# A change to a kernel

A Trainium2 kernel in raw Bass. Each change is traced through the code before it is run; then its result is given, and at the end why.

## The inputs

From the reference program:

~~~python
kernel_name = 'mk_macaron_d1_jaxref_r8_aeec90'
_drawn_inputs = setup_inputs
def setup_inputs(seed: int=0):
    np.random.seed(seed)
    _w = jnp.asarray
    def _L0_attn_setup():
        import jax, jax.numpy as jnp
        import numpy as np
        B, L, D, P = (4, 512, 128, 32)
        EPS = 1e-08
        def _feature_map(x):
            return jax.nn.elu(x) + 1.0
        key = jax.random.key(seed)
        kx, kq, kk, kv, kp = jax.random.split(key, 5)
        x = jax.random.normal(kx, (B, L, D), dtype=jnp.float32)
        scale = 1.0 / np.sqrt(D)
        Wq = jax.random.uniform(kq, (D, D), jnp.float32, -scale, scale)
        Wk = jax.random.uniform(kk, (D, D), jnp.float32, -scale, scale)
        Wv = jax.random.uniform(kv, (D, D), jnp.float32, -scale, scale)
        g = jax.random.normal(kp, (D, P), dtype=jnp.float32)
        proj, _ = jnp.linalg.qr(g, mode='reduced')
        return {'x': x, 'Wq': Wq, 'Wk': Wk, 'Wv': Wv, 'proj': proj}
    _L0_attn_in = _L0_attn_setup()
    def _L0_ffn_setup():
        import jax, jax.numpy as jnp
        import numpy as np
        D_MODEL = 128
        D_FF = 512
        N_EXPERTS = 4
        key = jax.random.key(seed)
        ks = jax.random.split(key, 8)
        s_in = 1.0 / np.sqrt(D_MODEL)
        s_ff = 1.0 / np.sqrt(D_FF)
        x = jax.random.normal(ks[0], (4, 256, D_MODEL), dtype=jnp.float32)
        W1 = jax.random.uniform(ks[1], (N_EXPERTS, D_MODEL, D_FF), jnp.float32, -s_in, s_in)
        b1 = jax.random.uniform(ks[2], (N_EXPERTS, D_FF), jnp.float32, -s_in, s_in)
        W2 = jax.random.uniform(ks[3], (N_EXPERTS, D_FF, D_MODEL), jnp.float32, -s_ff, s_ff)
        b2 = jax.random.uniform(ks[4], (N_EXPERTS, D_MODEL), jnp.float32, -s_ff, s_ff)
        Wg = jax.random.uniform(ks[5], (D_MODEL, N_EXPERTS), jnp.float32, -s_in, s_in)
        bg = jax.random.uniform(ks[6], (N_EXPERTS,), jnp.float32, -s_in, s_in)
        return {'x': x, 'W1': W1, 'b1': b1, 'W2': W2, 'b2': b2, 'Wg': Wg, 'bg': bg}
    _L0_ffn_in = _L0_ffn_setup()
    _d = {'L0_attn_x': _L0_attn_in['x'], 'L0_attn_Wq': _L0_attn_in['Wq'], 'L0_attn_Wk': _L0_attn_in['Wk'], 'L0_attn_Wv': _L0_attn_in['Wv'], 'L0_attn_proj': _L0_attn_in['proj'], 'L0_ffn_W1': _L0_ffn_in['W1'], 'L0_ffn_b1': _L0_ffn_in['b1'], 'L0_ffn_W2': _L0_ffn_in['W2'], 'L0_ffn_b2': _L0_ffn_in['b2'], 'L0_ffn_Wg': _L0_ffn_in['Wg'], 'L0_ffn_bg': _L0_ffn_in['bg']}
    _x0 = _d['L0_attn_x']
    _d['L0_attn_x'] = jax.random.normal(jax.random.fold_in(jax.random.key(seed), 1), (2, 2048, 128), dtype=_x0.dtype)
    del _x0
    return _d
def setup_inputs(seed=0):
    import zlib
    import numpy as np
    out = dict(_drawn_inputs(seed))
    spreads = {}
    factors = {}
    for name, (base, spread) in spreads.items():
        noise = np.random.default_rng([zlib.crc32(name.encode()), seed]).standard_normal(out[name].shape)
        drawn = base * np.exp(spread * noise) if base else spread * noise
        out[name] = jnp.asarray(drawn.astype(out[name].dtype))
    for name, factor in factors.items():
        out[name] = (out[name] * factor).astype(out[name].dtype)
    return out
~~~

## The kernel

This version passes the check below. Parts that the changes do not touch are left out, as marked.

~~~python
import concourse.bass as bass
from concourse import mybir
from contextlib import ExitStack
class Step:
    def __init__(self, j, k, turns16, bufs):
        self.j, self.k, self.turns16, self.bufs = j, k, turns16, bufs
    def plus(self, d):
        k = self.k + d
        return Step(self.j + d, k % self.bufs, self.turns16 + 16 * (k // self.bufs), self.bufs)
    def at_most(self, last):
        return not isinstance(self.j, int) or self.j <= last
def step_of(j, bufs):
    return Step(j, j % bufs, 16 * (j // bufs), bufs)
def run_steps(eng, head, loop_end, n, bufs, body, enter=None, before_loop=None):
    assert head % bufs == 0 and (loop_end - head) % bufs == 0
    shared = None
    for j in range(head):
        if enter and j % bufs == 0:
            shared = enter(j)
        body(step_of(j, bufs), shared)
    if before_loop:
        before_loop()
# ... lines 23 to 26 left out
    for j in range(loop_end, n):
        if enter and j % bufs == 0:
            shared = enter(j)
        body(step_of(j, bufs), shared)
def run_groups(eng, n, parts, before=None):
    most = max(lag for lag, _ in parts)
    loops = (n - 3) // 2
    def peeled(s):
        if before:
            before(s)
        for lag, body in parts:
            if 0 <= s - lag < n:
                body(step_of(s - lag, 2))
    for s in range(3):
        peeled(s)
    if before:
        before(3)
    with eng.Fori(3, 2 + 2 * loops, 2) as i:
        for u in range(2):
            st = Step(i + u, (1 + u) % 2, (i - 1) * 8 + 16 * ((1 + u) // 2), 2)
            for lag, body in parts:
                body(st.plus(-lag))
    for s in range(3 + 2 * loops, n + most):
        for lag, body in parts:
            if 0 <= s - lag < n:
                body(step_of(s - lag, 2))
class Stage:
    AHEAD = 2
    def __init__(self, sem):
        self.sem = sem
    def done(self, instruction):
        instruction.then_inc(self.sem, 1)
def need(eng, stage, j):
    if isinstance(j, int) and j < 0:
        return
    eng.wait_ge(stage.sem, j + 1 + Stage.AHEAD)
def build(nc, x, wq, wk, wv, proj, w1, b1, w2, b2, wg, bg, out):
    f32, bf16, i32 = mybir.dt.float32, mybir.dt.bfloat16, mybir.dt.int32
    ALU, ACT, AX = mybir.AluOpType, mybir.ActivationFunctionType, mybir.AxisListType
    P = 128
    B, L, D = x.shape
    TOKENS = B * L
    NE, _, F = w1.shape
    R = proj.shape[1]
    NC = F // P
    T0 = TOKENS // P
    T1 = T0 + NE - 1
    GS0, GS1 = 4, 5
    NG0, NG1 = T0 // GS0, T1 // GS1
    U = 4
    EW = F + NC
    EPS_LN, EPS_Z = 1e-5, 1e-8
    FAR = 2 * TOKENS
    BANK = 512
    assert D == P and T1 % GS1 == 0 and T0 % GS0 == 0 and B == 2 and B * R <= P
    x_rows = x.rearrange("b l d -> (b l) d").rearrange("(p t) d -> p t d", t=T0)
    out_rows = out.rearrange("b l d -> (b l) d")
    RW0, RW1 = 2 * D, 2 * D + 1
    rows0 = nc.dram_tensor("rows0", (TOKENS, RW0), f32, kind="Internal").ap()
    rows1 = nc.dram_tensor("rows1", (P * T1 + 1, RW1), f32, kind="Internal").ap()
    rows0_v = rows0.rearrange("(p t) c -> p t c", t=T0)
    rows1_v = rows1[0:P * T1, :].rearrange("(p t) c -> p t c", t=T1)
    with ExitStack() as ctx:
        def sb(name, shape, dt=f32):
            return ctx.enter_context(nc.sbuf_tensor(name, shape, dt))
        def pair(name, shape, dt=f32, n=2):
            return [sb(f"{name}{i}", shape, dt) for i in range(n)]
        def sem(name):
            return ctx.enter_context(nc.semaphore(name))
        def stages(prefix, names):
            return {n: Stage(sem(f"s_{prefix}_{n}")) for n in names.split()}
        W1 = sb("W1", [P, NE * EW])
        W2 = sb("W2", [P, NE * EW])
        B2 = sb("B2", [P, NE * EW])
        B1r = sb("B1r", [NE * NC, P])
        Wg = sb("Wg", [P, NE])
        Bg = sb("Bg", [P, NE])
        Wq = sb("Wq", [P, D])
        Wk = sb("Wk", [P, D])
        Wv = sb("Wv", [P, D])
        Pr = sb("Pr", [P, R])
        Wkq = sb("Wkq", [P, 2 * R])
# ... lines 109 to 117 left out
        lane_f = sb("lane_f", [P, T1])
# ... lines 119 to 124 left out
        X0 = sb("X0", [P, T0, D])
        X1 = sb("X1", [P, T1, D + 1])
        STATS = sb("STATS", [P, T1, 6])
        MR = sb("MR", [P, T1, 2])
        VE = sb("VE", [P, T1])
        QT = sb("QT", [B * R, T1 * P])
        DEN = sb("DEN", [P, T1])
        DENE = sb("DENE", [P, T1])
        Z = sb("Z", [P, T1])
        batch = sb("batch", [P, T1, B])
        xn = pair("xn", [P, GS1, D])
        XN = sb("XN", [P, T1, D])
        xnT = pair("xnT", [P, GS1 * P])
# ... lines 138 to 150 left out
        G = sb("G", [B * R, D])
        GT = sb("GT", [P, B * R])
        KV = sb("KV", [B * R, D])
# ... lines 154 to 156 left out
        AV = sb("AV", [P, T1, 3, T1], bf16)
        SL = sb("SL", [P, T1, P], bf16)
# ... lines 159 to 161 left out
        eq, pref, hot, hot2, where, where2, where3 = (
            sb(n, [P, NE, T1]) for n in ("eq", "pref", "hot", "hot2", "where", "where2", "where3"))
        top, first, filled, pos, posx, tile_f, gsum, ra, rb, rc, rd, empty = (
            sb(n, [P, T1]) for n in ("top", "first", "filled", "pos", "posx", "tile_f", "gsum", "ra", "rb", "rc", "rd",
                                     "empty"))
# ... lines 167 to 171 left out
        src = pair("src", [P, T1 + U], i32)
        g_in = pair("g_in", [P, RW1], n=U)
        g_idx = pair("g_idx", [P, 1], i32, n=U)
# ... lines 175 to 181 left out
        PA, PB, PC, PD = (ctx.enter_context(nc.psum_tensor(n, [P, 2 * BANK], f32)) for n in ("PA", "PB", "PC", "PD"))
        def bank(area, i, n):
            return area[:, BANK * i:BANK * i + n]
        PA_BANKS = [bank(PA, i, BANK) for i in range(2)]
        s_w = {n: sem("s_w_" + n) for n in ("w1", "w2", "b1", "b2", "wg", "bg", "wq", "wk", "wv", "pr")}
        HALF = T0 // 2
        s_xload = [sem(f"s_xload{i}") for i in range(2)]
        s_rows0x = sem("s_rows0x")
# ... lines 190 to 192 left out
        s_XN = [sem(f"s_XN{i}") for i in range(2)]
        s_padrow = sem("s_padrow")
        s_const = sem("s_const")
# ... lines 196 to 202 left out
        s_mid = sem("s_mid")
        s_midd = sem("s_midd")
        s_alone = {e.engine: sem(f"s_alone{n}")
                   for n, e in enumerate((nc.gpsimd, nc.vector, nc.tensor, nc.scalar, nc.sync))}
        s_rd = [sem(f"s_route_dve{f}") for f in range(2)]
        s_rp = [sem(f"s_route_pe{f}") for f in range(2)]
        l0 = stages("l0", "mr xn xT xTs mm lg")
        la = stages("la", "mr xn xT xTs mm kx feat km qm den gt qt qts")
        lb = stages("lb", "num x2 stat mean ve rstd nm nmr xn xT xTs mm lg")
        ffn = [stages(f"f{i}", "xT xTs w1e up hT res down out") for i in range(2)]
        s_idx = [sem(f"s_idx{i}") for i in range(2)]
        s_st = sem("s_st")
        s_gather = [[sem(f"s_gather{f}_{i}") for i in range(U)] for f in range(2)]
        s_scatter = [sem(f"s_scatter_{i}") for i in range(U)]
        block = ctx.enter_context(nc.Block())
        def alone(eng):
            eng.sem_inc(s_alone[eng.engine])
        def row(a, t, n=D):
            return a[:, bass.ds(t, 1), 0:n].rearrange("p a d -> p (a d)")
        def ln_variance(eng, f, piece, lo, hi):
            n = LN_STEPS * piece
            def did(i, wait=True):
                nonlocal n
                i.then_inc(s_ln[f], 1)
                n += 1
                if wait:
                    eng.wait_ge(s_ln[f], n)
# ... lines 230 to 237 left out
        LN_STEPS = 7
        def ln_rstd(eng, f, piece, gs, g0, g1):
            eng.wait_ge(s_ln[f], LN_STEPS * (piece + 1))
            for g in range(g0, g1):
                eng.tensor_tensor(MR[:, g * gs:(g + 1) * gs, 1], VE[:, g * gs:(g + 1) * gs], neghalf[:, 0:gs], ALU.pow)\
                   .then_inc(s_pow[f], 1)
        def ln_mr(eng, f, s, gs, st):
            eng.wait_ge(s_pow[f], st.j + 1)
            need(eng, s["xn"], st.j - 2)
            s["mr"].done(eng.tensor_copy(mr[st.k][:, 0:gs, :], MR[:, bass.ds(st.j * gs, gs), :]))
        def xn_free(eng, s, s_copied, st):
            need(eng, s["xT"], st.j - 2)
            if not (isinstance(st.j, int) and st.j < 2):
                eng.wait_ge(s_copied[st.k], st.turns16)
        def ln_norm(eng, X, s, s_copied, gs, st):
            k = st.k
            xn_free(eng, s, s_copied, st)
            need(eng, s["mr"], st.j)
            alone(eng)
            for t in range(gs):
                i = eng.tensor_scalar(xn[k][:, t, :], row(X, st.j * gs + t), mr[k][:, t, 0:1], mr[k][:, t, 1:2],
                                      ALU.subtract, ALU.mult)
            s["xn"].done(i)
        def ln_turn(eng, s, gs, areas, st):
            area = areas[st.k % len(areas)]
            need(eng, s["xn"], st.j)
            need(eng, s["xTs"], st.j - len(areas))
            alone(eng)
            for t in range(gs):
                i = eng.transpose(area[:, t * P:(t + 1) * P], xn[st.k][:, t, :], ident[:, :])
            s["xT"].done(i)
        def ln_copy(eng, s, gs, areas, st):
            area = areas[st.k % len(areas)]
            need(eng, s["xT"], st.j)
            need(eng, s["mm"], st.j - 2)
            s["xTs"].done(eng.activation(xnT[st.k][:, 0:gs * P], area[:, 0:gs * P], ACT.Copy))
        def gate_mm(eng, s, gs, st):
            need(eng, s["xTs"], st.j)
            need(eng, s["lg"], st.j - 2)
            for t in range(gs):
                i = eng.matmul(PB[:, BANK * st.k + t * NE:BANK * st.k + (t + 1) * NE], xnT[st.k][:, t * P:(t + 1) * P],
                               Wg[:, :], start=True, stop=True)
            s["mm"].done(i)
        def gate_add(eng, s, gs, st):
            need(eng, s["mm"], st.j)
            s["lg"].done(eng.tensor_tensor(lg[:, :, bass.ds(st.j * gs, gs)],
                                           bank(PB, st.k, gs * NE).rearrange("p (t e) -> p e t", e=NE),
                                           Bg[:, :].unsqueeze(2).to_broadcast([P, NE, gs]), ALU.add))
        SPLIT = 7
        AT = [{}, {}]
        def te(a, T):
            return a[:, :, 0:T].rearrange("p e t -> p t e")
        def route_dve(eng, f):
            T, n, at = (T0, T1)[f], [0], AT[f]
            def did(i, chain=True):
                i.then_inc(s_rd[f], 1)
                n[0] += 1
                if chain:
                    eng.wait_ge(s_rd[f], n[0])
            def reached(name):
                assert at[name] == n[0], (name, n[0])
            def over_e(a):
                return a[:, 0:T].unsqueeze(1).to_broadcast([P, NE, T])
            def wide(a):
                return a.unsqueeze(2).to_broadcast([P, T, T1])
            need(eng, (l0, lb)[f]["lg"], (NG0, NG1)[f] - 1)
            did(eng.tensor_reduce(top[:, 0:T], te(lg, T), AX.X, ALU.max))
            did(eng.tensor_tensor(eq[:, :, 0:T], lg[:, :, 0:T], over_e(top), ALU.is_ge))
            did(eng.scalar_tensor_tensor(out=pref[:, :, 0:T], in0=eq[:, :, 0:T], scalar=-8.0, in1=exp_no[:, :, 0:T],
                                         op0=ALU.mult, op1=ALU.add))
            did(eng.tensor_reduce(first[:, 0:T], te(pref, T), AX.X, ALU.min))
            did(eng.tensor_tensor(hot[:, :, 0:T], pref[:, :, 0:T], over_e(first), ALU.is_equal))
            h = hot
            if f:
# ... lines 312 to 338 left out
            did(eng.tensor_copy(pos_i[:, 0:T], p_[:, 0:T]))
            did(eng.tensor_scalar(tile_i[:, 0:T], pos_i[:, 0:T], 7, None, ALU.arith_shift_right), False)
            did(eng.tensor_scalar(slot_i[:, 0:T], pos_i[:, 0:T], P - 1, None, ALU.bitwise_and))
            did(eng.tensor_copy(tile_f[:, 0:T], tile_i[:, 0:T]), False)
            did(eng.tensor_copy(slot_b[:, 0:T], slot_i[:, 0:T]))
            a1 = AV[:, 0:T, 0, :]
            did(eng.tensor_tensor(a1, wide(tile_f[:, 0:T]), lane_f[:, :].unsqueeze(1).to_broadcast([P, T, T1]),
                                  ALU.is_equal))
            did(eng.tensor_scalar(AV[:, 0:T, 1, :], a1, part1[:, 0:1], None, ALU.mult), False)
            did(eng.tensor_tensor(AV[:, 0:T, 2, :], a1, wide(lane_f[:, 0:T]), ALU.mult), False)
            for c in range(0, T, SPLIT):
                w = min(SPLIT, T - c)
                did(eng.tensor_tensor(SL[:, c:c + w, :], slot_b[:, c:c + w].unsqueeze(2).to_broadcast([P, w, P]),
                                      lane_b[:, :].unsqueeze(1).to_broadcast([P, w, P]), ALU.is_equal), False)
                reached(f"slots{c // SPLIT}")
            for e in range(1, NE):
                did(eng.tensor_scalar(ge[:, e - 1, :], lane_f[:, :], tstart[:, e:e + 1], float(EW), ALU.is_ge, ALU.mult),
                    e == NE - 1)
            did(eng.tensor_tensor(gsum[:, :], ge[:, 0, :], ge[:, 1, :], ALU.add))
            did(eng.tensor_tensor(expert[f][:, 0:T1], gsum[:, :], ge[:, 2, :], ALU.add), False)
            eng.wait_ge(s_rp[f], 2)
            did(eng.tensor_copy(tab[:, :, :], PC[:, 0:2 * T1].rearrange("p (c t) -> p c t", t=T1)))
            did(eng.tensor_scalar(ra[:, :], tab[:, 0, :], -1.0, float(T), ALU.add, ALU.mult), False)
            did(eng.tensor_scalar(empty[:, :] if f == 0 else rd[:, :], tab[:, 0, :], 0.0, None, ALU.is_equal))
            if f == 0:
                did(eng.tensor_tensor(rb[:, :], ra[:, :], tab[:, 1, :], ALU.add))
                did(eng.tensor_scalar(src[0][:, 0:T1], rb[:, :], 0.0, None, ALU.max), False)
                reached("done")
                did(eng.scalar_tensor_tensor(out=rc[:, :], in0=empty[:, :], scalar=float(FAR), in1=rb[:, :],
                                             op0=ALU.mult, op1=ALU.add), False)
                did(eng.tensor_scalar(filled[:, :], empty[:, :], -1.0, 1.0, ALU.mult, ALU.add), False)
                did(eng.tensor_scalar(batch[:, :, 1], tab[:, 0, :], float(P // B + 1), None, ALU.is_ge))
                did(eng.tensor_copy(X1[:, :, D:D + 1].bitcast(i32).rearrange("p t a -> p (t a)"), rc[:, :]), False)
                did(eng.tensor_tensor(batch[:, :, 0], filled[:, :], batch[:, :, 1], ALU.subtract))
            else:
                did(eng.tensor_tensor(rb[:, :], ra[:, :], tab[:, 1, :], ALU.add), False)
                did(eng.tensor_scalar(rc[:, :], rd[:, :], float((P + 1) * T1), None, ALU.mult))
                did(eng.tensor_tensor(src[1][:, 0:T1], rb[:, :], rc[:, :], ALU.add))
                reached("done")
        def route_counts():
            for f, T in enumerate((T0, T1)):
                c = AT[f]
                c["hot"] = 6 + f
                slots = c["hot"] + 1 + 13 + f + 5 + 3
                for i in range(-(-T // SPLIT)):
                    c[f"slots{i}"] = slots + i + 1
                c["done"] = slots + -(-T // SPLIT) + (NE - 1) + 2 + 3 + (2 if f == 0 else 3)
        route_counts()
        def route_pe(eng, f):
            T = (T0, T1)[f]
            eng.wait_ge(s_rd[f], AT[f]["hot"])
            eng.matmul(PC[:, 0:NE * T], ones_b[:, :], hot_b[:, 0:NE * T], start=True, stop=True)
            eng.matmul(PC[:, BANK:BANK + NE * T], below_b[:, :], hot_b[:, 0:NE * T], start=True, stop=True)\
               .then_inc(s_rp[f], 1)
            for t in range(T):
                if t % SPLIT == 0:
                    eng.wait_ge(s_rd[f], AT[f][f"slots{t // SPLIT}"])
                i = eng.matmul(PC[:, 0:2 * T1], SL[:, t, :], AV[:, t, 1:3, :].rearrange("p c t -> p (c t)"),
                               start=(t == 0), stop=(t == T - 1))
            i.then_inc(s_rp[f], 1)
        def ffn_pool(eng, f):
            s, rows, RW = ffn[f], (rows0, rows1)[f], (RW0, RW1)[f]
            eng.wait_ge(s_rd[f], AT[f]["done"])
            if f == 0:
                eng.wait_ge(s_rows0x, 16)
                for k in range(2):
                    eng.wait_ge(s_rows0n[k], 16 * (NG0 // 2))
            else:
                eng.wait_ge(s_padrow, 16)
                eng.wait_ge(s_rows1x, 16 * NG1)
                for k in range(2):
                    eng.wait_ge(s_rows1n[k], 16 * ((NG1 + 1 - k) // 2))
            def gather(st):
                k = st.k
                need(eng, s["res"], st.j - U)
                alone(eng)
                eng.indirect_dma_start(out=g_in[k][:, 0:RW], out_offset=None, in_=rows,
                                       in_offset=bass.IndirectOffsetOnAxis(ap=g_idx[k][:, 0:1], axis=0))\
                   .then_inc(s_gather[f][k], 16)
            def scatter(st):
                k = st.k
                need(eng, s["out"], st.j)
                alone(eng)
                eng.indirect_dma_start(out=out_rows, out_offset=bass.IndirectOffsetOnAxis(ap=o_idx[k][:, 0:1], axis=0),
                                       in_=o_out[k][:, :], in_offset=None,
                                       bounds_check=TOKENS - 1, oob_is_err=False).then_inc(s_scatter[k], 16)
            eng.wait_ge(s_idx[f], U)
            if f == 0:
                run_steps(eng, U, T1 - T1 % U, T1, U, lambda st, _: gather(st))
                return
            LEAD = U + 2
            for j in range(LEAD):
                gather(step_of(j, U))
            def both(st, _):
                if st.at_most(T1 - 1 - LEAD):
                    gather(st.plus(LEAD))
                scatter(st)
            last = T1 - T1 % U - U
            run_steps(eng, U, last, T1, U, both)
            for k in range(U):
                eng.wait_ge(s_scatter[k], 16 * ((T1 - k + U - 1) // U))
        def experts_of(eng, f, j, n):
            _, values = nc.values_load_multi_w_load_instructions(
                expert[f][0:1, bass.ds(j, n)], engines=[eng.engine], min_val=0, max_val=(NE - 1) * EW,
                skip_runtime_bounds_check_because="DVE sums at most NE-1 comparisons times EW")
            return values
        def ffn_pe(eng, f):
            s = ffn[f]
            ln_at = (RW0, RW1)[f] - D
            if f == 0:
                eng.wait_ge(s_w["w1"], 16)
                eng.wait_ge(s_w["w2"], 16 * NE)
            eng.wait_ge(s_rd[f], AT[f]["done"])
            def turn_in(st):
                eng.wait_ge(s_gather[f][st.k], st.turns16 + 16)
                s["xT"].done(eng.transpose(bank(PD, st.k % 2, P), g_in[st.k][:, ln_at:ln_at + D], ident[:, :]))
# ... lines 455 to 469 left out
            def load(j):
                return experts_of(eng, f, j, min(U, T1 - j) if isinstance(j, int) else U)
# ... lines 472 to 483 left out
        def ffn_act(eng, f):
            s = ffn[f]
            def copy_in(st):
                need(eng, s["xT"], st.j)
                s["xTs"].done(eng.activation(hT_in[st.k % 2][:, :], bank(PD, st.k % 2, P), ACT.Copy))
            def gelu(st):
                need(eng, s["up"], st.j)
                for c in range(NC):
                    i = eng.activation(hT[st.k][:, c * P:(c + 1) * P],
                                       PA[:, BANK * (st.k % 2) + c * P:BANK * (st.k % 2) + (c + 1) * P], ACT.Gelu,
                                       bias=w1e[st.k][:, F + c:F + c + 1])
                s["hT"].done(i)
            copy_in(step_of(0, U))
            copy_in(step_of(1, U))
            gelu(step_of(0, U))
            copy_in(step_of(2, U))
            gelu(step_of(1, U))
            def body(st, _):
                if st.at_most(T1 - 4):
                    copy_in(st.plus(3))
                if st.at_most(T1 - 3):
                    gelu(st.plus(2))
            run_steps(eng, U, T1 - 3, T1, U, body)
        def ffn_dve(eng, f):
            s = ffn[f]
            def weights(st, e):
                s["w1e"].done(eng.tensor_copy(w1e[st.k][:, :], W1[:, bass.ds(e, EW)]))
# ... lines 511 to 528 left out
            def stat(j):
                need(eng, s["out"], j)
                alone(eng)
                eng.bn_stats(row(STATS, j, 6), row(X1, j)).then_inc(s_st, 1)
            def load(j):
                n = U + 1 if not isinstance(j, int) else min(U + 1, T1 - 3 - j)
                return experts_of(eng, f, j + 3, n) if n > 0 else None
            for j in range(U):
                eng.tensor_copy(g_idx[j][:, :], src[f][:, j:j + 1]).then_inc(s_idx[f], 1)
            e0 = experts_of(eng, f, 0, U)
            for j in range(U):
                weights(step_of(j, U), e0[j])
            for j in range(3):
                need(eng, s["xT"], j)
                residual(step_of(j, U), e0[j])
# ... lines 544 to 554 left out
        def masked(eng, o, c, st):
            m = batch[:, bass.ds(st.j * GS1, GS1), :].unsqueeze(3).to_broadcast([P, GS1, B, R])
            return eng.tensor_tensor(o[st.k][:, :, :].rearrange("p t (b r) -> p t b r", b=B),
                                     feat[st.k][:, :, c:c + R].unsqueeze(2).to_broadcast([P, GS1, B, R]), m, ALU.mult)
        def la_features(eng, st):
            k = st.k
            need(eng, la["kx"], st.j)
            need(eng, la["qm"], st.j - 2)
            la["feat"].done(eng.scalar_tensor_tensor(out=feat[k][:, :, :], in0=expo[k][:, :, :], scalar=1.0,
                                                     in1=relu[k][:, :, :], op0=ALU.min, op1=ALU.add))
            need(eng, la["gt"], st.j - 2)
            need(eng, la["feat"], st.j)
            alone(eng)
            la["km"].done(masked(eng, kmask, 0, st))
            la["den"].done(eng.tensor_reduce(DEN[:, bass.ds(st.j * GS1, GS1)], feat[k][:, :, R:2 * R], AX.X, ALU.add))
        def la_query_mask(eng, st):
            need(eng, la["feat"], st.j)
            need(eng, la["qt"], st.j - 2)
            alone(eng)
            la["qm"].done(masked(eng, qmask, R, st))
        def keep_xn(st):
            need(nc.sync, la["xn"], st.j)
            alone(nc.sync)
            nc.sync.dma_start(XN[:, bass.ds(st.j * GS1, GS1), :], xn[st.k][:, :, :]).then_inc(s_XN[st.k], 16)
        def la_sum(eng, st):
            k = st.k
            need(eng, la["km"], st.j)
            eng.wait_ge(s_XN[k], st.turns16 + 16)
            alone(eng)
            for t in range(GS1):
# ... lines 585 to 593 left out
        def la_mm(eng, st):
# ... lines 595 to 599 left out
            la["mm"].done(i)
        def la_act_q(eng, st):
            need(eng, la["qt"], st.j)
            alone(eng)
            la["qts"].done(eng.activation(QT[:, bass.ds(st.j * (GS1 * P), GS1 * P)], PD[0:B * R, 0:GS1 * P], ACT.Copy))
        def la_act_exp(eng, st):
            k = st.k
            need(eng, la["mm"], st.j)
            need(eng, la["feat"], st.j - 2)
            v = bank(PB, k, GS1 * 2 * R)
            eng.activation(relu[k][:, :, :].rearrange("p t c -> p (t c)"), v, ACT.Relu)
            la["kx"].done(eng.activation(expo[k][:, :, :].rearrange("p t c -> p (t c)"), v, ACT.Exp))
        def lb_queries(eng, st):
            need(eng, lb["num"], st.j - 2)
            alone(eng)
            eng.dma_start(qs[st.k][:, :], QT[:, bass.ds(st.j * (GS1 * P), GS1 * P)]).then_inc(s_qs[st.k], 16)
        def lb_rstd(eng, st):
            k = st.k
            need(eng, lb["mean"], st.j)
            need(eng, lb["xn"], st.j - 2)
            alone(eng)
            lb["ve"].done(eng.tensor_scalar(ve[k][:, :], mv[k][:, :, 1], EPS_LN, None, ALU.add))
            lb["nm"].done(eng.tensor_scalar(nmean[k][:, :], mv[k][:, :, 0], -1.0, None, ALU.mult))
            need(eng, lb["ve"], st.j)
            lb["rstd"].done(eng.tensor_tensor(rstd[k][:, :], ve[k][:, :], neghalf[:, 0:GS1], ALU.pow))
            need(eng, lb["nm"], st.j)
            need(eng, lb["rstd"], st.j)
            lb["nmr"].done(eng.tensor_tensor(nmr[k][:, :], nmean[k][:, :], rstd[k][:, :], ALU.mult))
        def lb_num(eng, st):
            eng.wait_ge(s_qs[st.k], st.turns16 + 16)
            need(eng, lb["x2"], st.j - 2)
            alone(eng)
            for t in range(GS1):
                i = eng.matmul((PC, PD)[st.k][:, t * P:(t + 1) * P], qs[st.k][:, t * P:(t + 1) * P], KV[:, :],
                               start=True, stop=True)
            lb["num"].done(i)
# ... lines 636 to 654 left out
        def lb_norm(eng, st):
            k = st.k
            need(eng, lb["nmr"], st.j)
            xn_free(eng, lb, s_rows1n, st)
            alone(eng)
            for t in range(GS1):
                i = eng.activation(xn[k][:, t, :], row(X1, st.j * GS1 + t), ACT.Identity,
                                   bias=nmr[k][:, t:t + 1], scale=rstd[k][:, t:t + 1])
            lb["xn"].done(i)
        def ahead(eng, s, names):
            for n in names.split():
                for _ in range(Stage.AHEAD):
                    eng.sem_inc(s[n].sem)
        @block.sync
        def _(eng):
            for i in range(2):
                eng.dma_start(X0[:, i * HALF:(i + 1) * HALF, :], x_rows[:, i * HALF:(i + 1) * HALF, :])\
                   .then_inc(s_xload[i], 16)
            eng.dma_start(Wg[:, :], wg).then_inc(s_w["wg"], 16)
            eng.dma_start(Bg[:, :], bg.unsqueeze(0).to_broadcast([P, NE])).then_inc(s_w["bg"], 16)
            for n, t, a in (("wq", Wq, wq), ("wk", Wk, wk), ("wv", Wv, wv), ("pr", Pr, proj)):
                eng.dma_start(t[:, :], a).then_inc(s_w[n], 16)
            eng.dma_start(B1r[:, :], b1.rearrange("e (c p) -> (e c) p", p=P)).then_inc(s_w["b1"], 16)
            for i in range(2):
                eng.wait_ge(s_xload[i], 16)
            eng.dma_start(rows0_v[:, :, 0:D], X0[:, :, :]).then_inc(s_rows0x, 16)
            def store0(st):
                need(eng, l0["xn"], st.j)
                alone(eng)
                eng.dma_start(rows0_v[:, bass.ds(st.j * GS0, GS0), D:2 * D], xn[st.k][:, 0:GS0, :])\
                   .then_inc(s_rows0n[st.k], 16)
            run_groups(eng, NG0, [(0, store0)])
            eng.wait_ge(s_const, 9)
            eng.dma_start(rows1[P * T1:P * T1 + 1, :], padrow[:, :]).then_inc(s_padrow, 16)
            def store1x(st):
                need(eng, lb["x2"], st.j)
                alone(eng)
                eng.dma_start(rows1_v[:, bass.ds(st.j * GS1, GS1), 0:D + 1], X1[:, bass.ds(st.j * GS1, GS1), :])\
                   .then_inc(s_rows1x, 16)
            def store1n(st):
                need(eng, lb["xn"], st.j)
                alone(eng)
                eng.dma_start(rows1_v[:, bass.ds(st.j * GS1, GS1), D + 1:RW1],
                              xn[st.k][:, :, :]).then_inc(s_rows1n[st.k], 16)
            run_groups(eng, NG1, [(0, keep_xn)])
            need(eng, la["qts"], NG1 - 1)
            run_groups(eng, NG1, [(0, lambda st: lb_queries(eng, st)), (2, store1x), (3, store1n)])
        @block.gpsimd
        def _(eng):
            ahead(eng, la, "qm")
            ahead(eng, lb, "ve rstd nm nmr")
            eng.memset(ident[:, :], 0.0).then_inc(s_const, 1)
            eng.memset(below[:, :], -1.0).then_inc(s_const, 1)
            eng.memset(neghalf[:, :], -0.5).then_inc(s_const, 1)
            eng.memset(padrow[:, :], 0.0).then_inc(s_const, 1)
            eng.wait_ge(s_const, 4)
            eng.affine_select(out=ident[:, :], in_=ident[:, :], compare_op=ALU.not_equal, fill=1.0, base=0,
                              pattern=[[-1, P]], channel_multiplier=1).then_inc(s_const, 1)
            eng.affine_select(out=below[:, :], in_=below[:, :], compare_op=ALU.is_ge, fill=0.0, base=0,
                              pattern=[[-1, P]], channel_multiplier=1).then_inc(s_const, 1)
            eng.iota(lane_i[:, :], pattern=[[1, P]], base=0, channel_multiplier=0).then_inc(s_const, 1)
            eng.iota(part_i[:, :], pattern=[[1, 1]], base=1, channel_multiplier=1).then_inc(s_const, 1)
            eng.iota(padrow[:, D:D + 1].bitcast(i32), pattern=[[0, 1]], base=FAR, channel_multiplier=0)\
               .then_inc(s_const, 1)
            eng.iota(exp_no_i[:, :, :], pattern=[[1, NE], [0, T1]], base=0, channel_multiplier=0).then_inc(s_const, 1)
            for i in range(2):
                ln_rstd(eng, 0, i, GS0, i * NG0 // 2, (i + 1) * NG0 // 2)
            ffn_pool(eng, 0)
            ln_rstd(eng, 1, 0, GS1, 0, NG1)
            run_groups(eng, NG1, [(0, lambda st: la_query_mask(eng, st))])
            run_groups(eng, NG1, [(0, lambda st: lb_rstd(eng, st))])
            ffn_pool(eng, 1)
        @block.vector
        def _(eng):
            ahead(eng, l0, "mr xn lg")
            ahead(eng, la, "mr xn feat km den")
            ahead(eng, lb, "x2 stat mean lg")
            for f in range(2):
                ahead(eng, ffn[f], "w1e res out")
            eng.wait_ge(s_const, 10)
            eng.memset(ones_b[:, :], 1.0).then_inc(s_constd, 1)
            eng.memset(zeros[:, :], 0.0).then_inc(s_constd, 1)
            for f in range(2):
                eng.memset(src[f][:, T1:T1 + U], 0).then_inc(s_constd, 1)
                eng.memset(expert[f][:, T1:T1 + U], 0).then_inc(s_constd, 1)
            eng.tensor_copy(below_b[:, :], below[:, :]).then_inc(s_constd, 1)
            eng.tensor_copy(lane_b[:, :], lane_i[:, :]).then_inc(s_constd, 1)
            eng.tensor_copy(lane_f[:, :], lane_i[:, 0:T1]).then_inc(s_constd, 1)
            eng.tensor_copy(part1[:, :], part_i[:, :]).then_inc(s_constd, 1)
            eng.tensor_copy(exp_no[:, :, :], exp_no_i[:, :, :]).then_inc(s_constd, 1)
            for i in range(2):
                eng.wait_ge(s_xload[i], 16)
                for t in range(i * HALF, (i + 1) * HALF):
                    eng.bn_stats(STATS[:, t, :], X0[:, t, :]).then_inc(s_st, 1)
                eng.wait_ge(s_st, (i + 1) * HALF)
                ln_variance(eng, 0, i, i * HALF, (i + 1) * HALF)
            eng.wait_ge(s_w["bg"], 16)
            run_groups(eng, NG0, [(0, lambda st: ln_mr(eng, 0, l0, GS0, st)),
                                  (1, lambda st: ln_norm(eng, X0, l0, s_rows0n, GS0, st)),
                                  (3, lambda st: gate_add(eng, l0, GS0, st))])
            route_dve(eng, 0)
            eng.wait_ge(s_w["w1"], 16)
            eng.wait_ge(s_w["b2"], 16)
            b2v = B2[:, :].rearrange("p (e f) -> p e f", e=NE)[:, :, 0:D]
            eng.tensor_scalar(b2v, b2v, 0.5, None, ALU.mult).then_inc(s_foldd, 1)
            eng.wait_ge(s_fold, 1)
            eng.tensor_copy(Wkq[:, :], PD[:, 0:2 * R]).then_inc(s_foldd, 1)
            eng.tensor_copy(WvT[:, :], PD[:, BANK:BANK + D]).then_inc(s_foldd, 1)
            eng.tensor_copy(W1[:, :].rearrange("p (e f) -> p e f", e=NE)[:, :, F:EW],
                            PD[:, 2 * R:2 * R + NE * NC].rearrange("p (e c) -> p e c", e=NE)).then_inc(s_foldd, 1)
            eng.wait_ge(s_foldd, 4)
            ffn_dve(eng, 0)
            eng.wait_ge(s_st, T0 + T1)
            ln_variance(eng, 1, 0, 0, T1)
            run_groups(eng, NG1, [(0, lambda st: ln_mr(eng, 1, la, GS1, st)), (3, lambda st: la_features(eng, st)),
                                  (1, lambda st: ln_norm(eng, X1, la, s_XN, GS1, st))])
            need(eng, la["gt"], NG1 - 1)
            eng.tensor_copy(G[:, :], PC[0:B * R, 0:D]).then_inc(s_midd, 1)
            need(eng, la["den"], NG1 - 1)
            eng.tensor_scalar(DENE[:, :], DEN[:, :], EPS_Z, None, ALU.add).then_inc(s_midd, 1)
            eng.wait_ge(s_midd, 2)
            eng.reciprocal(Z[:, :], DENE[:, :]).then_inc(s_midd, 1)
            eng.wait_ge(s_mid, 1)
            eng.tensor_copy(GT[:, :], bank(PC, 1, B * R)).then_inc(s_midd, 1)
            eng.wait_ge(s_mid, 2)
            eng.tensor_copy(KV[:, :], PC[0:B * R, 0:D]).then_inc(s_midd, 1)
            eng.wait_ge(s_midd, 5)
            run_groups(eng, NG1, [(0, lambda st: lb_x2(eng, st)), (3, lambda st: gate_add(eng, lb, GS1, st))])
            route_dve(eng, 1)
            ffn_dve(eng, 1)
        @block.tensor
        def _(eng):
            ahead(eng, l0, "xT mm")
            ahead(eng, la, "xT mm gt qt")
            ahead(eng, lb, "num xT mm")
            for f in range(2):
                ahead(eng, ffn[f], "xT up down")
            eng.wait_ge(s_const, 10)
            eng.wait_ge(s_constd, 11)
            eng.wait_ge(s_w["wg"], 16)
            run_groups(eng, NG0, [(0, lambda st: ln_turn(eng, l0, GS0, PA_BANKS, st)),
                                  (1, lambda st: gate_mm(eng, l0, GS0, st))])
            for n in ("wq", "wk", "wv", "pr", "b1"):
                eng.wait_ge(s_w[n], 16)
            eng.matmul(PD[:, 0:R], Wk[:, :], Pr[:, :], start=True, stop=True)
            eng.matmul(PD[:, R:2 * R], Wq[:, :], Pr[:, :], start=True, stop=True)
            eng.transpose(PD[:, BANK:BANK + D], Wv[:, :], ident[:, :])
            eng.transpose(PD[:, 2 * R:2 * R + NE * NC], B1r[:, :], ident[0:NE * NC, 0:NE * NC]).then_inc(s_fold, 1)
            route_pe(eng, 0)
            eng.wait_ge(s_foldd, 4)
            ffn_pe(eng, 0)
            need(eng, ffn[0]["out"], T1 - 1)
            eng.matmul(PC[0:B * R, 0:D], zeros[:, 0:B * R], zeros[:, 0:D], start=True, stop=False)
            run_groups(eng, NG1, [(1, lambda st: la_mm(eng, st)), (0, lambda st: ln_turn(eng, la, GS1, [PA], st)),
                                  (3, lambda st: la_sum(eng, st))])
            eng.wait_ge(s_midd, 1)
            eng.transpose(bank(PC, 1, B * R), G[:, :], ident[0:B * R, 0:B * R]).then_inc(s_mid, 1)
            eng.wait_ge(s_midd, 4)
            eng.matmul(PC[0:B * R, 0:D], GT[:, :], WvT[:, :], start=True, stop=True).then_inc(s_mid, 1)
            eng.wait_ge(s_midd, 5)
            run_groups(eng, NG1, [(0, lambda st: lb_num(eng, st)), (3, lambda st: gate_mm(eng, lb, GS1, st)),
                                  (2, lambda st: ln_turn(eng, lb, GS1, [PA], st))])
            route_pe(eng, 1)
            ffn_pe(eng, 1)
        @block.scalar
        def _(eng):
            ahead(eng, l0, "xTs")
            ahead(eng, la, "xTs kx qts")
            ahead(eng, lb, "xn xTs")
            for f in range(2):
                ahead(eng, ffn[f], "xTs hT")
            w1_v, w2_v, b2_v = (a[:, :].rearrange("p (e f) -> p e f", e=NE) for a in (W1, W2, B2))
            eng.wait_ge(s_xload[0], 16)
            eng.dma_start(w1_v[:, :, 0:F], w1.rearrange("e d f -> d e f")).then_inc(s_w["w1"], 16)
            for e in range(NE):
                eng.dma_start(w2_v[:, e, 0:F].rearrange("p (c d) -> p c d", c=NC),
                              w2[e, :, :].rearrange("(c p) d -> p c d", p=P)).then_inc(s_w["w2"], 16)
            eng.dma_start(b2_v[:, :, 0:D], b2.unsqueeze(0).to_broadcast([P, NE, D])).then_inc(s_w["b2"], 16)
            def warm_up(function):
                eng.activation(warm[:, :], neghalf[:, 0:1], function).then_inc(s_warm, 1)
            eng.wait_ge(s_const, 4)
            run_groups(eng, NG0, [(0, lambda st: ln_copy(eng, l0, GS0, PA_BANKS, st))])
            warm_up(ACT.Gelu)
            ffn_act(eng, 0)
            warm_up(ACT.Exp)
            run_groups(eng, NG1, [(1, lambda st: la_act_exp(eng, st)), (3, lambda st: la_act_q(eng, st)),
                                  (0, lambda st: ln_copy(eng, la, GS1, [PA], st))])
            run_groups(eng, NG1, [(0, lambda st: lb_norm(eng, st)),
                                  (1, lambda st: ln_copy(eng, lb, GS1, [PA], st))])
            warm_up(ACT.Gelu)
            ffn_act(eng, 1)
_INS = ['L0_attn_x', 'L0_attn_Wq', 'L0_attn_Wk', 'L0_attn_Wv', 'L0_attn_proj',
        'L0_ffn_W1', 'L0_ffn_b1', 'L0_ffn_W2', 'L0_ffn_b2', 'L0_ffn_Wg', 'L0_ffn_bg']
def kernel(**inputs):
# ... lines 849 to 854 left out
    for name in _INS:
        a = _np.ascontiguousarray(inputs[name])
        arrays[f"in_{name}_dram"] = a
        args.append(nc.dram_tensor(f"in_{name}_dram", a.shape, _mybir.dt.from_np(a.dtype), kind="ExternalInput").ap())
    shape = arrays["in_L0_attn_x_dram"].shape
    args.append(nc.dram_tensor("out_0_dram", shape, _mybir.dt.float32, kind="ExternalOutput").ap())
# ... lines 861 to 864 left out
~~~

## The check

Each version is built for the chip and then run in the instruction-level simulator with its race detector on. The run must end, and the outputs must be finite and agree with the reference within bounds. A version can fail by a data race, a semaphore race, a deadlock, NaN or inf, wrong values, a read of memory that it has not written, or a refusal by the build. The simulator fills memory that was never written with NaN and refuses most reads of bytes that still belong to an earlier tile.

## Change 1, to the kernel above

~~~diff
--- before.py
+++ after.py
@@ -75,6 +75,7 @@
     NG0, NG1 = T0 // GS0, T1 // GS1
     U = 4
     EW = F + NC
+    WG = 96
     EPS_LN, EPS_Z = 1e-5, 1e-8
     FAR = 2 * TOKENS
     BANK = 512
@@ -99,7 +100,7 @@
         W2 = sb("W2", [P, NE * EW])
         B2 = sb("B2", [P, NE * EW])
         B1r = sb("B1r", [NE * NC, P])
-        Wg = sb("Wg", [P, NE])
+        Wg = sb("Wg", [P, WG])
         Bg = sb("Bg", [P, NE])
         Wq = sb("Wq", [P, D])
         Wk = sb("Wk", [P, D])
@@ -206,6 +207,7 @@
                    for n, e in enumerate((nc.gpsimd, nc.vector, nc.tensor, nc.scalar, nc.sync))}
         s_rd = [sem(f"s_route_dve{f}") for f in range(2)]
         s_rp = [sem(f"s_route_pe{f}") for f in range(2)]
+        s_rpool = [sem(f"s_route_pool{f}") for f in range(2)]
         l0 = stages("l0", "mr xn xT xTs mm lg")
         la = stages("la", "mr xn xT xTs mm kx feat km qm den gt qt qts")
         lb = stages("lb", "num x2 stat mean ve rstd nm nmr xn xT xTs mm lg")
@@ -275,18 +277,24 @@
             need(eng, s["xTs"], st.j)
             need(eng, s["lg"], st.j - 2)
             for t in range(gs):
-                i = eng.matmul(PB[:, BANK * st.k + t * NE:BANK * st.k + (t + 1) * NE], xnT[st.k][:, t * P:(t + 1) * P],
+                i = eng.matmul(PB[:, BANK * st.k + t * WG:BANK * st.k + (t + 1) * WG], xnT[st.k][:, t * P:(t + 1) * P],
                                Wg[:, :], start=True, stop=True)
             s["mm"].done(i)
         def gate_add(eng, s, gs, st):
             need(eng, s["mm"], st.j)
             s["lg"].done(eng.tensor_tensor(lg[:, :, bass.ds(st.j * gs, gs)],
-                                           bank(PB, st.k, gs * NE).rearrange("p (t e) -> p e t", e=NE),
+                                           bank(PB, st.k, gs * WG).rearrange("p (t e) -> p e t", e=WG)[:, 0:NE, :],
                                            Bg[:, :].unsqueeze(2).to_broadcast([P, NE, gs]), ALU.add))
         SPLIT = 7
         AT = [{}, {}]
         def te(a, T):
             return a[:, :, 0:T].rearrange("p e t -> p t e")
+        def wide(a, T):
+            return a[:, 0:T].unsqueeze(2).to_broadcast([P, T, T1])
+        def route_pool(eng, f):
+            T = (T0, T1)[f]
+            eng.wait_ge(s_rd[f], AT[f]["tile"])
+            eng.tensor_tensor(AV[:, 0:T, 2, :], AV[:, 0:T, 0, :], wide(lane_f, T), ALU.mult).then_inc(s_rpool[f], 1)
         def route_dve(eng, f):
             T, n, at = (T0, T1)[f], [0], AT[f]
             def did(i, chain=True):
@@ -296,10 +304,11 @@
                     eng.wait_ge(s_rd[f], n[0])
             def reached(name):
                 assert at[name] == n[0], (name, n[0])
+            def first_rows():
+                for j in range(U):
+                    eng.tensor_copy(g_idx[j][:, :], src[f][:, j:j + 1]).then_inc(s_idx[f], 1)
             def over_e(a):
                 return a[:, 0:T].unsqueeze(1).to_broadcast([P, NE, T])
-            def wide(a):
-                return a.unsqueeze(2).to_broadcast([P, T, T1])
             need(eng, (l0, lb)[f]["lg"], (NG0, NG1)[f] - 1)
             did(eng.tensor_reduce(top[:, 0:T], te(lg, T), AX.X, ALU.max))
             did(eng.tensor_tensor(eq[:, :, 0:T], lg[:, :, 0:T], over_e(top), ALU.is_ge))
@@ -342,10 +351,10 @@
             did(eng.tensor_copy(tile_f[:, 0:T], tile_i[:, 0:T]), False)
             did(eng.tensor_copy(slot_b[:, 0:T], slot_i[:, 0:T]))
             a1 = AV[:, 0:T, 0, :]
-            did(eng.tensor_tensor(a1, wide(tile_f[:, 0:T]), lane_f[:, :].unsqueeze(1).to_broadcast([P, T, T1]),
+            did(eng.tensor_tensor(a1, wide(tile_f, T), lane_f[:, :].unsqueeze(1).to_broadcast([P, T, T1]),
                                   ALU.is_equal))
+            reached("tile")
             did(eng.tensor_scalar(AV[:, 0:T, 1, :], a1, part1[:, 0:1], None, ALU.mult), False)
-            did(eng.tensor_tensor(AV[:, 0:T, 2, :], a1, wide(lane_f[:, 0:T]), ALU.mult), False)
             for c in range(0, T, SPLIT):
                 w = min(SPLIT, T - c)
                 did(eng.tensor_tensor(SL[:, c:c + w, :], slot_b[:, c:c + w].unsqueeze(2).to_broadcast([P, w, P]),
@@ -362,8 +371,9 @@
             did(eng.tensor_scalar(empty[:, :] if f == 0 else rd[:, :], tab[:, 0, :], 0.0, None, ALU.is_equal))
             if f == 0:
                 did(eng.tensor_tensor(rb[:, :], ra[:, :], tab[:, 1, :], ALU.add))
-                did(eng.tensor_scalar(src[0][:, 0:T1], rb[:, :], 0.0, None, ALU.max), False)
+                did(eng.tensor_scalar(src[0][:, 0:T1], rb[:, :], 0.0, None, ALU.max))
                 reached("done")
+                first_rows()
                 did(eng.scalar_tensor_tensor(out=rc[:, :], in0=empty[:, :], scalar=float(FAR), in1=rb[:, :],
                                              op0=ALU.mult, op1=ALU.add), False)
                 did(eng.tensor_scalar(filled[:, :], empty[:, :], -1.0, 1.0, ALU.mult, ALU.add), False)
@@ -375,11 +385,13 @@
                 did(eng.tensor_scalar(rc[:, :], rd[:, :], float((P + 1) * T1), None, ALU.mult))
                 did(eng.tensor_tensor(src[1][:, 0:T1], rb[:, :], rc[:, :], ALU.add))
                 reached("done")
+                first_rows()
         def route_counts():
             for f, T in enumerate((T0, T1)):
                 c = AT[f]
                 c["hot"] = 6 + f
-                slots = c["hot"] + 1 + 13 + f + 5 + 3
+                c["tile"] = c["hot"] + 1 + 13 + f + 5 + 1
+                slots = c["tile"] + 1
                 for i in range(-(-T // SPLIT)):
                     c[f"slots{i}"] = slots + i + 1
                 c["done"] = slots + -(-T // SPLIT) + (NE - 1) + 2 + 3 + (2 if f == 0 else 3)
@@ -390,6 +402,7 @@
             eng.matmul(PC[:, 0:NE * T], ones_b[:, :], hot_b[:, 0:NE * T], start=True, stop=True)
             eng.matmul(PC[:, BANK:BANK + NE * T], below_b[:, :], hot_b[:, 0:NE * T], start=True, stop=True)\
                .then_inc(s_rp[f], 1)
+            eng.wait_ge(s_rpool[f], 1)
             for t in range(T):
                 if t % SPLIT == 0:
                     eng.wait_ge(s_rd[f], AT[f][f"slots{t // SPLIT}"])
@@ -533,8 +546,6 @@
             def load(j):
                 n = U + 1 if not isinstance(j, int) else min(U + 1, T1 - 3 - j)
                 return experts_of(eng, f, j + 3, n) if n > 0 else None
-            for j in range(U):
-                eng.tensor_copy(g_idx[j][:, :], src[f][:, j:j + 1]).then_inc(s_idx[f], 1)
             e0 = experts_of(eng, f, 0, U)
             for j in range(U):
                 weights(step_of(j, U), e0[j])
@@ -610,6 +621,8 @@
             eng.activation(relu[k][:, :, :].rearrange("p t c -> p (t c)"), v, ACT.Relu)
             la["kx"].done(eng.activation(expo[k][:, :, :].rearrange("p t c -> p (t c)"), v, ACT.Exp))
         def lb_queries(eng, st):
+            need(eng, la["qts"], st.j)
+            alone(eng)
             need(eng, lb["num"], st.j - 2)
             alone(eng)
             eng.dma_start(qs[st.k][:, :], QT[:, bass.ds(st.j * (GS1 * P), GS1 * P)]).then_inc(s_qs[st.k], 16)
@@ -670,21 +683,22 @@
             for i in range(2):
                 eng.dma_start(X0[:, i * HALF:(i + 1) * HALF, :], x_rows[:, i * HALF:(i + 1) * HALF, :])\
                    .then_inc(s_xload[i], 16)
-            eng.dma_start(Wg[:, :], wg).then_inc(s_w["wg"], 16)
+            eng.wait_ge(s_const, 5)
+            eng.dma_start(Wg[:, 0:NE], wg).then_inc(s_w["wg"], 16)
             eng.dma_start(Bg[:, :], bg.unsqueeze(0).to_broadcast([P, NE])).then_inc(s_w["bg"], 16)
             for n, t, a in (("wq", Wq, wq), ("wk", Wk, wk), ("wv", Wv, wv), ("pr", Pr, proj)):
                 eng.dma_start(t[:, :], a).then_inc(s_w[n], 16)
             eng.dma_start(B1r[:, :], b1.rearrange("e (c p) -> (e c) p", p=P)).then_inc(s_w["b1"], 16)
             for i in range(2):
                 eng.wait_ge(s_xload[i], 16)
-            eng.dma_start(rows0_v[:, :, 0:D], X0[:, :, :]).then_inc(s_rows0x, 16)
             def store0(st):
                 need(eng, l0["xn"], st.j)
                 alone(eng)
                 eng.dma_start(rows0_v[:, bass.ds(st.j * GS0, GS0), D:2 * D], xn[st.k][:, 0:GS0, :])\
                    .then_inc(s_rows0n[st.k], 16)
             run_groups(eng, NG0, [(0, store0)])
-            eng.wait_ge(s_const, 9)
+            eng.dma_start(rows0_v[:, :, 0:D], X0[:, :, :]).then_inc(s_rows0x, 16)
+            eng.wait_ge(s_const, 10)
             eng.dma_start(rows1[P * T1:P * T1 + 1, :], padrow[:, :]).then_inc(s_padrow, 16)
             def store1x(st):
                 need(eng, lb["x2"], st.j)
@@ -697,7 +711,6 @@
                 eng.dma_start(rows1_v[:, bass.ds(st.j * GS1, GS1), D + 1:RW1],
                               xn[st.k][:, :, :]).then_inc(s_rows1n[st.k], 16)
             run_groups(eng, NG1, [(0, keep_xn)])
-            need(eng, la["qts"], NG1 - 1)
             run_groups(eng, NG1, [(0, lambda st: lb_queries(eng, st)), (2, store1x), (3, store1n)])
         @block.gpsimd
         def _(eng):
@@ -707,7 +720,8 @@
             eng.memset(below[:, :], -1.0).then_inc(s_const, 1)
             eng.memset(neghalf[:, :], -0.5).then_inc(s_const, 1)
             eng.memset(padrow[:, :], 0.0).then_inc(s_const, 1)
-            eng.wait_ge(s_const, 4)
+            eng.memset(Wg[:, :], 0.0).then_inc(s_const, 1)
+            eng.wait_ge(s_const, 5)
             eng.affine_select(out=ident[:, :], in_=ident[:, :], compare_op=ALU.not_equal, fill=1.0, base=0,
                               pattern=[[-1, P]], channel_multiplier=1).then_inc(s_const, 1)
             eng.affine_select(out=below[:, :], in_=below[:, :], compare_op=ALU.is_ge, fill=0.0, base=0,
@@ -719,10 +733,12 @@
             eng.iota(exp_no_i[:, :, :], pattern=[[1, NE], [0, T1]], base=0, channel_multiplier=0).then_inc(s_const, 1)
             for i in range(2):
                 ln_rstd(eng, 0, i, GS0, i * NG0 // 2, (i + 1) * NG0 // 2)
+            route_pool(eng, 0)
             ffn_pool(eng, 0)
             ln_rstd(eng, 1, 0, GS1, 0, NG1)
             run_groups(eng, NG1, [(0, lambda st: la_query_mask(eng, st))])
             run_groups(eng, NG1, [(0, lambda st: lb_rstd(eng, st))])
+            route_pool(eng, 1)
             ffn_pool(eng, 1)
         @block.vector
         def _(eng):
@@ -731,7 +747,7 @@
             ahead(eng, lb, "x2 stat mean lg")
             for f in range(2):
                 ahead(eng, ffn[f], "w1e res out")
-            eng.wait_ge(s_const, 10)
+            eng.wait_ge(s_const, 11)
             eng.memset(ones_b[:, :], 1.0).then_inc(s_constd, 1)
             eng.memset(zeros[:, :], 0.0).then_inc(s_constd, 1)
             for f in range(2):
@@ -766,8 +782,9 @@
             ffn_dve(eng, 0)
             eng.wait_ge(s_st, T0 + T1)
             ln_variance(eng, 1, 0, 0, T1)
-            run_groups(eng, NG1, [(0, lambda st: ln_mr(eng, 1, la, GS1, st)), (3, lambda st: la_features(eng, st)),
-                                  (1, lambda st: ln_norm(eng, X1, la, s_XN, GS1, st))])
+            run_groups(eng, NG1, [(1, lambda st: ln_norm(eng, X1, la, s_XN, GS1, st)),
+                                  (0, lambda st: ln_mr(eng, 1, la, GS1, st)),
+                                  (3, lambda st: la_features(eng, st))])
             need(eng, la["gt"], NG1 - 1)
             eng.tensor_copy(G[:, :], PC[0:B * R, 0:D]).then_inc(s_midd, 1)
             need(eng, la["den"], NG1 - 1)
@@ -789,7 +806,7 @@
             ahead(eng, lb, "num xT mm")
             for f in range(2):
                 ahead(eng, ffn[f], "xT up down")
-            eng.wait_ge(s_const, 10)
+            eng.wait_ge(s_const, 11)
             eng.wait_ge(s_constd, 11)
             eng.wait_ge(s_w["wg"], 16)
             run_groups(eng, NG0, [(0, lambda st: ln_turn(eng, l0, GS0, PA_BANKS, st)),
@@ -812,8 +829,9 @@
             eng.wait_ge(s_midd, 4)
             eng.matmul(PC[0:B * R, 0:D], GT[:, :], WvT[:, :], start=True, stop=True).then_inc(s_mid, 1)
             eng.wait_ge(s_midd, 5)
-            run_groups(eng, NG1, [(0, lambda st: lb_num(eng, st)), (3, lambda st: gate_mm(eng, lb, GS1, st)),
-                                  (2, lambda st: ln_turn(eng, lb, GS1, [PA], st))])
+            need(eng, la["qts"], NG1 - 1)
+            run_groups(eng, NG1, [(0, lambda st: lb_num(eng, st)), (2, lambda st: ln_turn(eng, lb, GS1, [PA], st)),
+                                  (3, lambda st: gate_mm(eng, lb, GS1, st))])
             route_pe(eng, 1)
             ffn_pe(eng, 1)
         @block.scalar
@@ -837,8 +855,9 @@
             warm_up(ACT.Gelu)
             ffn_act(eng, 0)
             warm_up(ACT.Exp)
-            run_groups(eng, NG1, [(1, lambda st: la_act_exp(eng, st)), (3, lambda st: la_act_q(eng, st)),
-                                  (0, lambda st: ln_copy(eng, la, GS1, [PA], st))])
+            run_groups(eng, NG1, [(1, lambda st: la_act_exp(eng, st)),
+                                  (0, lambda st: ln_copy(eng, la, GS1, [PA], st)),
+                                  (3, lambda st: la_act_q(eng, st))])
             run_groups(eng, NG1, [(0, lambda st: lb_norm(eng, st)),
                                   (1, lambda st: ln_copy(eng, lb, GS1, [PA], st))])
             warm_up(ACT.Gelu)
~~~

### Trace

1. The hunks in order. Sizes: P=128, T0=32, NE=4, T1=35, NG0=8, NG1=7, U=4, R=32.
- `WG = 96`; `Wg` grows to [128, 96].
- New semaphores `s_rpool[f]`.
- `gate_mm` and `gate_add` stride PB by WG instead of NE.
- `wide` is hoisted; new `route_pool` writes `AV[:, 0:T, 2, :]` on GpSimd.
- `first_rows` moves the `g_idx` copies and `s_idx` increments into `route_dve`; the `src[0]` write becomes chained.
- `route_counts` gains `"tile"`; `route_pe` waits on `s_rpool`.
- `lb_queries` waits per group on `la["qts"]`.
- Sync: `s_const` 5 before the `Wg` load, `rows0_v[:, :, 0:D]` store moved later, padrow wait 9 to 10, `need(la["qts"], NG1 - 1)` removed.
- GpSimd: memset of `Wg`, `route_pool` calls.
- `s_const` waits 10 to 11 on Vector and Tensor.
- Part order changed in three `run_groups`; Tensor gains `need(la["qts"], NG1 - 1)`.

2. `s_const`. GpSimd now increments five memsets, two affine_selects and four iotas: 11. GpSimd's own wait of 5 covers all memsets. Sync waits 5 before `Wg[:, 0:NE]`; the sixth increment cannot come before GpSimd's own wait of 5, so 5 means all five memsets, and the memset precedes the DMA. The padrow iota is number 5+2+3 = 10, matching Sync's wait, shifted by one as before. Vector and Tensor wait for the total, 11.

3. Scalar keeps `eng.wait_ge(s_const, 4)`. Before, 4 was all memsets, fenced by GpSimd's own wait. Now it is four of five. Can the count reach 4 without `neghalf`, the third? The Trainium skill, GPSIMD Engine Reference, says each core works through instructions in turn and an instruction completes when all eight cores finish, so the third memset completes before the fifth. Also `warm_up` reads `neghalf` only after `ln_copy`, which waits on Tensor's `xT`, itself behind `s_const` 11. The read is covered on two paths; the value 4 still falls on a fixed instruction, the padrow memset.

4. Tensor's read of `Wg[:, :]`: columns 4..95 come from the memset (`s_const` 11), columns 0..3 from the DMA (`s_w["wg"]` 16, a single DMA). No unwritten bytes.

5. PB layout. Layer 0: 4·96 = 384 columns; lb: 5·96 = 480, both under 512. Slot 1, t=4 writes 512+384 = 896 to 992, inside bank 1. Each matmul has `start=True, stop=True`, and clearing bits leaves earlier data intact. `gate_add` rearranges to [P, 96, gs] and takes `[:, 0:NE, :]`, shape [P, 4, gs], matching `lg` and the `Bg` broadcast; one PSUM input only. Waits on `mm` and `lg` j-2 are unchanged.

6. Counts. Old slots base: hot+1+13+f+5+3, covering a1, AV1, AV2. New `tile` = hot+20+f is a1; slots base = tile+1 is AV1. For f=0: hot 6, tile 26, slots0 28, slots4 32, done 27+5+3+2+3+2 = 42. For f=1: hot 7, tile 28, base 29. One instruction left, one count dropped, so every `reached` holds. Lines 312 to 338 are left out; the totals follow from the old formula. `first_rows` counts on `s_idx`, not `s_rd`.

7. `route_pool`. It waits `s_rd[f] >= tile`, the chained a1 write. It reads `AV[..,0,:]` (bf16) and `lane_f` (fp32), both SBUF, and writes a bf16 SBUF slice: no PSUM operand. `lane_f` was written by Vector far earlier; Vector's chained waits after it and the `s_rd` edge carry the order, and Tensor's `s_constd` 11 sits upstream of `lg`. Vector concurrently writes `AV[..,1,:]`: per t, bytes 70..139 against GpSimd's 140..209, disjoint; both only read slice 0. Tensor waits `s_rpool[f] >= 1` before reading `AV[:, t, 1:3, :]`. For f=1, is the overwrite of slice 2 after f=0's matmuls? Those end in `s_rp[0]` 2, which Vector waits for before any f=1 work, and GpSimd waits on `s_rd[1]`. Vector's f=1 write of a1 follows GpSimd's f=0 read through `s_rpool[0]` then `s_rp[0]`. The mixed dtypes on GpSimd are the open point; the Trainium skill does not say they are refused.

8. Deadlock at `route_pool`? For f=0 all `ln_rstd` pows are issued before it, and Vector's path to a1 needs nothing later from GpSimd. For f=1 all `lb_rstd` groups precede it. No cycle forms.

9. `first_rows`. It reads `src[f][:, 0:4]` after a now-chained write in both branches. For f=1, are f=0's gathers done with `g_idx`? The copies are on Vector after `ffn_dve(eng, 0)`, the la and lb phases, all downstream of gather completion through `xT`. `ffn_pool` still waits `s_idx[f] >= 4`. Later `g_idx` refills sit in left-out lines of `ffn_dve`; four increments still come first.

10. The `rows0` x-store now follows `store0`; it still follows the `s_xload` waits, and `ffn_pool` waits `s_rows0x` 16. No printed line writes `X0` again.

11. `lb_queries`. Group j reads QT columns 640j..640j+639, written by `la_act_q` group j; the wait is `qts >= j+3` (AHEAD 2): j=0 gives 3, j=6 gives 9, the total 2+7. What else did the removed Sync wait protect? It kept `lb_num` from writing PD (slot 1, 640 columns) while Scalar still copied `PD[0:64, 0:640]`. Tensor's new `need(la["qts"], 6)` before `lb_num` restores that. Scalar's last `la_act_q` needs only `qt` 6, already issued by Tensor, so the wait is met.

12. Vector la order: norm(s-1), mr(s), features(s-3). norm(s-1) needs mr(s-1), the previous step; mr(s) needs xn(s-2). Tensor per step: la_mm(s-1), turn(s), la_sum(s-3). Scalar: exp(s-1), copy(s), q(s-3). norm(j), at step j+1, needs xT(j-2), so Tensor past la_sum(j-6), needing km(j-6) from Vector's step j-3. features(j) needs kx(j): Scalar step j+1, after copy(j) and q(j-3), which needs la_sum(j-3), Tensor step j, after turn(j), needing xn(j) from step j+1, earlier than step j+3. `qm(j-2)` needs feat(j-2) and qt(j-4), both earlier. turn(j) needs xTs(j-1), after q(j-5). The remaining waits in `la_mm` and `la_sum` are left out; the printed ones form no cycle.

13. Tensor lb order: num(s), turn(s-2), gate_mm(s-3). turn(s-2) needs xTs(s-3) from Scalar, which needs mm(s-5), two steps back, and xn(s-2), needing rows1n of s-4 and `lb_rstd`. gate_mm(s-3) then finds xTs(s-3) met. With s=3: turn(1) needs xTs(0), produced after turn(0) at step 2. `lb_x2` is left out. PA and PB reuse keep their own waits.

14. Weighing. No printed line shows a race, bad count, cycle or unwritten read. The riskiest new access is GpSimd's write of `AV[:, 0:T, 2, :]`, closed by `wait_ge(s_rd[f], AT[f]["tile"])` before it and `wait_ge(s_rpool[f], 1)` on Tensor. Residual risks are Scalar's unchanged `s_const` 4 and the builder's view of the GpSimd operands. The forecast is a pass.

Verdict before the run: it passes the check (chance of passing: 72 in 100).

### Result

The version passed the check.

## Why change 1 passed

A near version failed with a data race:

~~~text
PsumBankConflict: PSUM bank conflict (core 0): PE WRITE(PD) and the earlier Activation READ(PD) both use PSUM bank 6, partitions 0-31, and nothing orders them: the earlier instruction is Activation instruction #219 and engine PE is only synchronized with Activation instructions through #218.
Prior Instruction I-4021 : ACT Activation out=[dt.float32@QT_set+3840:[[4480, 64], [1, 640]]] in=[dt.float32@PD_set:[[1024, 64], [1, 640]], 0, 1, 0] func=ActivationFunctionType.Copy  update:S[s_la_qts]++1
[cut]
~~~

From that version to this one:

~~~diff
--- before.py
+++ after.py
@@ -783,6 +783,7 @@
             eng.wait_ge(s_st, T0 + T1)
             ln_variance(eng, 1, 0, 0, T1)
-            run_groups(eng, NG1, [(0, lambda st: ln_mr(eng, 1, la, GS1, st)), (3, lambda st: la_features(eng, st)),
-                                  (1, lambda st: ln_norm(eng, X1, la, s_XN, GS1, st))])
+            run_groups(eng, NG1, [(1, lambda st: ln_norm(eng, X1, la, s_XN, GS1, st)),
+                                  (0, lambda st: ln_mr(eng, 1, la, GS1, st)),
+                                  (3, lambda st: la_features(eng, st))])
             need(eng, la["gt"], NG1 - 1)
             eng.tensor_copy(G[:, :], PC[0:B * R, 0:D]).then_inc(s_midd, 1)
@@ -829,4 +830,5 @@
             eng.matmul(PC[0:B * R, 0:D], GT[:, :], WvT[:, :], start=True, stop=True).then_inc(s_mid, 1)
             eng.wait_ge(s_midd, 5)
+            need(eng, la["qts"], NG1 - 1)
             run_groups(eng, NG1, [(0, lambda st: lb_num(eng, st)), (2, lambda st: ln_turn(eng, lb, GS1, [PA], st)),
                                   (3, lambda st: gate_mm(eng, lb, GS1, st))])
~~~

The weakest place is PD, where the attention phase hands over to `lb_num`. `la_act_q` reads `PD[0:B * R, 0:GS1 * P]` on Scalar, and `lb_num` writes `(PC, PD)[st.k]`, so group 1 writes PD. In the original kernel, Sync's `need(eng, la["qts"], NG1 - 1)` stood before every `qs` load, and `lb_num` waits on `s_qs`, so Tensor was ordered behind all seven copies indirectly.

The change makes that wait per group. Group 1's load then needs only `qts` ≥ 1+1+2 = 4, not 9. Tensor's new `need(eng, la["qts"], NG1 - 1)` waits for 6+1+2 = 9 and restores the order.

The near version lacks that line. It also differs in the order of Vector's `la` parts, but `ln_norm`, `ln_mr` and `la_features` do not touch PD, and the reorder adds no wait on `qts`. Its prior instruction I-4021 writes `QT_set+3840`, and 3840 = 6·640, so it is the last `la_act_q`. The message does not print the PE instruction; by the code, the first TensorE write to PD after the attention groups is the first matmul of `lb_num` group 1, into bank 6, and every later write to PD also stands behind the new wait. PE was synchronized with Activation only through #218, one short of #219.

The message gives the rule: accesses by two engines to one bank and partition range must be ordered. The Trainium skill, "PSUM — Partial Sum Buffer", agrees: two engines on one bank and quadrant at once raise a collision error and corrupt reads. Neither version was run on a chip.

The trace in hindsight. The forecast was right. Step 11 decided it: it asked what the removed Sync wait also protected, found `lb_num`'s PD write against Scalar's copy, and closed it with Tensor's new wait. Step 14 ranked GpSimd's `AV` write as riskiest; the near run points to PD. Steps 6, 9, 12 and 13 rested partly on left-out lines (`route_dve`, `ffn_dve`, `la_sum`, `lb_x2`). Step 3 inferred in-order completion of GpSimd memsets; its second path, through Tensor's `s_const` 11, holds by the code. The result settles that the build accepts `route_pool`'s mixed dtypes and that the checker accepts Scalar's `s_const` 4; on a chip, not run.

To carry over. When a wait for the last group is relaxed to a per-group wait, list every downstream instruction that was ordered through it indirectly. Check above all a TensorE write into a PSUM bank that the earlier phase's last group still reads, and confirm that a wait on the full count precedes that write.
